# Vector-engine wait thinning in the chunk loop, row ends read in place by the tensor engine, split base loads, and re-cut accumulator clearing

A Trainium2 kernel in raw Bass, reviewed for correctness before it was run.

## The reference

~~~python
import numpy as np
import jax
import jax.numpy as jnp
def _softmax(x, axis=-1):
    return jax.nn.softmax(x, axis=axis)
def _gelu(x):
    return jax.nn.gelu(x, approximate=True)
def _silu(x):
    return jax.nn.silu(x)
def _sigmoid(x):
    return jax.nn.sigmoid(x)
def _layernorm(x, axis=-1, eps=1e-05):
    m = jnp.mean(x, axis=axis, keepdims=True)
    v = jnp.var(x, axis=axis, keepdims=True)
    return (x - m) / jnp.sqrt(v + eps)
def _scatter_add(tgt, idx, src, axis=0):
    return tgt.at[idx].add(src)
def _segment_sum(src, seg, n):
    return jax.ops.segment_sum(src, seg, n)
kernel_name = 'mk_gnn_preln_d1_gnn_r8_646952'
def setup_inputs(seed: int=0):
    np.random.seed(seed)
    _w = jnp.asarray
    def _rec_inputs():
        import jax
        import jax.numpy as jnp
        _gk = jax.random.key(seed)
        x = -0.000202 + 1 * jax.random.normal(jax.random.fold_in(_gk, 1), (12500, 64), jnp.float32)
        src = jax.random.randint(jax.random.fold_in(_gk, 2), (200000,), 0, 12500, jnp.int32)
        dst = jax.random.randint(jax.random.fold_in(_gk, 3), (200000,), 0, 12500, jnp.int32)
        _o = jnp.argsort(dst, stable=True)
        src = src[_o]
        dst = dst[_o]
        edge_attr_64 = -8.16379e-05 + 0.999858 * jax.random.normal(jax.random.fold_in(_gk, 12), (200000, 64), jnp.float32)
        return (x, src, dst, edge_attr_64)
    x, src, dst, edge_attr_64 = _rec_inputs()
    def _L0_gnn_setup():
        import jax, jax.numpy as jnp
        import numpy as np
        N_NODES = 12500
        N_EDGES = 200000
        IN_SIZE = 64
        OUT_SIZE = 64
        N_HEADS = 2
        NEG_SLOPE = 0.2
        BN_EPS = 1e-05
        key = jax.random.key(seed)
        ks = jax.random.split(key, 8)
        atom = jax.random.normal(ks[0], (N_NODES, IN_SIZE), dtype=jnp.float32)
        bond = jax.random.normal(ks[1], (N_EDGES, IN_SIZE), dtype=jnp.float32)
        W = jax.random.normal(ks[2], (IN_SIZE, OUT_SIZE * N_HEADS), dtype=jnp.float32) * 0.1
        attn_l = jax.random.normal(ks[3], (N_HEADS, OUT_SIZE), dtype=jnp.float32) * 0.1
        attn_r = jax.random.normal(ks[4], (N_HEADS, OUT_SIZE), dtype=jnp.float32) * 0.1
        bn_gamma = jnp.ones((OUT_SIZE,), dtype=jnp.float32)
        bn_beta = jnp.zeros((OUT_SIZE,), dtype=jnp.float32)
        src = jax.random.randint(ks[5], (N_EDGES,), 0, N_NODES, dtype=jnp.int32)
        dst = jax.random.randint(ks[6], (N_EDGES,), 0, N_NODES, dtype=jnp.int32)
        return {'atom': atom, 'bond': bond, 'W': W, 'attn_l': attn_l, 'attn_r': attn_r, 'bn_gamma': bn_gamma, 'bn_beta': bn_beta, 'src': src, 'dst': dst}
    _L0_gnn_all = _L0_gnn_setup()
    _L0_gnn_in = {k: v for k, v in _L0_gnn_all.items() if k in ('W', 'attn_l', 'attn_r', 'bn_gamma', 'bn_beta')}
    del _L0_gnn_all
    return {'x': x, 'src': src, 'dst': dst, 'edge_attr_64': edge_attr_64, 'L0_gnn_W': _L0_gnn_in['W'], 'L0_gnn_attn_l': _L0_gnn_in['attn_l'], 'L0_gnn_attn_r': _L0_gnn_in['attn_r'], 'L0_gnn_bn_gamma': _L0_gnn_in['bn_gamma'], 'L0_gnn_bn_beta': _L0_gnn_in['bn_beta']}
def reference(x, src, dst, edge_attr_64, L0_gnn_W, L0_gnn_attn_l, L0_gnn_attn_r, L0_gnn_bn_gamma, L0_gnn_bn_beta):
    import jax
    import jax.numpy as jnp
    def _L0_gnn_ref(atom, bond, W, attn_l, attn_r, bn_gamma, bn_beta, src, dst):
        import jax, jax.numpy as jnp
        import numpy as np
        N_NODES = 12500
        N_EDGES = 200000
        IN_SIZE = 64
        OUT_SIZE = 64
        N_HEADS = 2
        NEG_SLOPE = 0.2
        BN_EPS = 1e-05
        N = atom.shape[0]
        H, D = attn_l.shape
        h_edge = ((atom[src] + bond) @ W).reshape(-1, H, D)
        h_node = (atom @ W).reshape(-1, H, D)
        el = jnp.einsum('ehd,hd->eh', h_edge, attn_l)
        er = jnp.einsum('nhd,hd->nh', h_node, attn_r)
        s = el + er[dst]
        s = jnp.where(s > 0, s, NEG_SLOPE * s)
        smax = jax.ops.segment_max(s, dst, num_segments=N)
        ex = jnp.exp(s - smax[dst])
        denom = jax.ops.segment_sum(ex, dst, num_segments=N)
        alpha = ex / denom[dst]
        ft = jax.ops.segment_sum(h_edge * alpha[..., None], dst, num_segments=N)
        h = ft.mean(axis=1)
        mu = h.mean(axis=0)
        var = h.var(axis=0)
        h = (h - mu) / jnp.sqrt(var + BN_EPS) * bn_gamma + bn_beta
        h = jax.nn.relu(h)
        return h
    h = jnp.maximum(_layernorm(x, axis=-1), 0.0)
    x = x + _L0_gnn_ref(h, edge_attr_64, L0_gnn_W, L0_gnn_attn_l, L0_gnn_attn_r, L0_gnn_bn_gamma, L0_gnn_bn_beta, src, dst)
    return x
_drawn_inputs = setup_inputs
def setup_inputs(seed=0):
    import zlib
    import numpy as np
    out = dict(_drawn_inputs(seed))
    spreads = {'L0_gnn_bn_gamma': (1.0, 0.2), 'L0_gnn_bn_beta': (0.0, 0.1)}
    factors = {}
    for name, (base, spread) in spreads.items():
        noise = np.random.default_rng([zlib.crc32(name.encode()), seed]).standard_normal(out[name].shape)
        drawn = base * np.exp(spread * noise) if base else spread * noise
        out[name] = jnp.asarray(drawn.astype(out[name].dtype))
    for name, factor in factors.items():
        out[name] = (out[name] * factor).astype(out[name].dtype)
    return out
~~~

## The kernel before

This version passed the check below.

Parts that the change does not touch are left out, as marked.

~~~python
import concourse.bass as bass
from concourse import mybir
from contextlib import ExitStack
N, E, F, H = 12500, 200000, 64, 2
P = 128
EPP = 2
GROUP = P * EPP
WIN = 32
CG = 16
CT = CG * EPP
NQ = 4
GQ, TQ = CG // NQ, CT // NQ
RAW = 2
CHUNK = CG * GROUP
NCH = -(-E // CHUNK)
NGR = -(-E // GROUP)
NGP = NCH * CG
RP = 112
RG = NGP // RP
assert RP * RG == NGP
FULL = E // GROUP
TAIL = E - FULL * GROUP
assert TAIL % EPP == 0 and FULL + 1 == NGR
EPAD = NGP * GROUP
NACC = N + WIN
NP_, NB = 125, 100
assert NP_ * NB == N
PS = (0, 112, 125)
EW_ROWS = 12512
F1 = F + 1
BIG = 1.0e37
NEG_SLOPE, LN_EPS, BN_EPS = 0.2, 1e-5, 1e-5
BP = 96
GT = 125
SROW = H + H * (F + 1)
assert E % GT == 0 and N % GT == 0
NR = 2
ZBL = NP_ * NR
NZ = N // ZBL
assert NZ * ZBL == N
LAG = 2
ZIN = NZ - 1
def z_upto(c):
    return ZIN if c == NCH - 1 else max(0, c - LAG + 1)
def gnn_kernel(nc, x, src, dst, ea, W, attn_l, attn_r, gamma, beta, out):
    f32, i32 = mybir.dt.float32, mybir.dt.int32
    ALU, ACT, AX = mybir.AluOpType, mybir.ActivationFunctionType, mybir.AxisListType
    def view(ap, dims, off=0):
        return bass.AP(ap.tensor, ap.offset + off, [list(ap.ap[0])] + [list(d) for d in dims])
    with ExitStack() as ctx:
        def sb(name, shape, dt=f32):
            return ctx.enter_context(nc.sbuf_tensor(name, shape, dt))
        def sem(name):
            return ctx.enter_context(nc.semaphore(name))
        h_tab = nc.dram_tensor("h_tab", (N, F), f32, kind="Internal").ap()
        er_tab = nc.dram_tensor("er_tab", ((EW_ROWS + WIN) * H,), f32, kind="Internal").ap()
        er_win = nc.dram_tensor("er_win", (EW_ROWS, WIN * H), f32, kind="Internal").ap()
        dst_pad = nc.dram_tensor("dst_pad", (EPAD + 2,), i32, kind="Internal").ap()
        state_tab = nc.dram_tensor("state_tab", (N, SROW), f32, kind="Internal").ap()
        acc = sb("acc", [P, H, NACC])
        accf = acc[:, :, :].rearrange("p h n -> p (h n)")
        SLOT = CT * F
# ... lines 63 to 87 left out
        flag = sb("flag", [P, 1], i32)[BP:BP + 1]
        flag_n = sb("flag_n", [P, 2])[BP:BP + 1]
        wz = sb("wz", [F1, H, F1])
        gb = sb("gb", [P, 2, F])
        R2 = H * CG
        s_raw = sb("s_raw", [P, H, CG, EPP])
        s_lr = sb("s_lr", [P, H, CG, EPP])
        sdif = sb("sdif", [P, H, CG, EPP])
        p_e = sb("p_e", [P, H, CT])
        drow2_i = sb("drow2_i", [R2, GROUP + 2], i32)
        drow = sb("drow", [R2, GROUP + 2])
        pen = sb("pen", [R2, GROUP + 1])
        pen_first = sb("pen_first", [R2, GROUP])
        pen_last = sb("pen_last", [R2, GROUP])
        fw = sb("fw", [R2, GROUP])
        bw = sb("bw", [R2, GROUP])
        mx = sb("mx", [R2, GROUP])
        rowsum = sb("rowsum", [R2, 6])
        tail_in = sb("tail_in", [1, H, CG + 1])
        head_in = sb("head_in", [1, H, CG + 1])
        cin = sb("cin", [1, H, CG])
        cout = sb("cout", [1, H, CG])
        cc = sb("cc", [R2, 2])
        fmax = sb("fmax", [1, H, 1])
        fdif = sb("fdif", [1, H])
        fexp = sb("fexp", [1, H])
        rden = sb("rden", [P, NR, H])
# ... lines 115 to 118 left out
        TAILC, HEADC, CONNF, LINKF, CONNB, LINKB = range(6)
        xln = view(accf, [[F, NB], [1, F]])
        tln = view(accf, [[F, NB], [1, F]], NB * F)
        o = 2 * NB * F
        srow_i = view(accf, [[GROUP, RG], [1, GROUP]], o).bitcast(i32)
        srow = view(accf, [[GROUP, RG], [1, GROUP]], o + RG * GROUP)
        GW = GROUP + 1
# ... lines 126 to 145 left out
        odd_n = lend(2)
        ln_a, ln_b, ln_m, er = lend(NB), lend(NB), lend(NB), lend(NB, H)
        quarter = lend(RP, EPP)
        g_mean, g_var = lend(CT), lend(CT)
        g_sq = view(accf, [[F, CT], [1, F]], NB * F + RG * H * P)
        assert RG * H * P + CT * F <= NB * F
        st = view(scaled[:, 0, 0, :], [[F, 6], [1, F]])
        due = lend(3, NCH - LAG)[BP:BP + 1]
        due_all = lend(NCH - LAG).bitcast(i32)
        due_i = due_all[BP:BP + 1]
        bases = lend(NGP)[BP:BP + 1].bitcast(i32)
        mid = (NB * F + taken[0]) // 2
        CLEAR = [(taken[0], H * NACC), (0, NB * F), (NB * F, mid), (mid, taken[0])]
        given = [0]
        def piece(*dims):
            size = 1
            for d in dims:
                size *= d
            given[0] += size
            assert given[0] <= 2 * SLOT
            step_, ap = size, []
            for d in dims:
                step_ //= d
                ap.append([step_, d])
            return view(work[:, :], ap, given[0] - size)[0:GT]
        g_src, g_dst, g_to, g_row_i = (piece(n).bitcast(i32) for n in (1, 1, 1, GT))
        g_row, g_same, g_apart, g_below, g_tmp = (piece(GT) for _ in range(5))
        g_dstf, g_dup, g_h, g_ea, g_er = piece(1), piece(1), piece(F), piece(F), piece(H)
        g_e, g_prod, g_s, g_diag, g_sb = piece(F1), piece(F), piece(H), piece(H, GT), piece(H, GT)
        g_mx, g_dif, g_ex, g_u = piece(H), piece(2 * H), piece(2 * H), piece(H, F1)
        g_old, g_new, g_init = piece(SROW), piece(SROW), piece(SROW)
        pt = [ctx.enter_context(nc.psum_tensor(f"pt{i}", [P, 512], f32)) for i in range(2)]
        p_s = ctx.enter_context(nc.psum_tensor("p_s", [P, 512], f32))
        p_m = ctx.enter_context(nc.psum_tensor("p_m", [P, 512], f32))
        p_r = ctx.enter_context(nc.psum_tensor("p_r", [P, 512], f32))
        p_q = ctx.enter_context(nc.psum_tensor("p_q", [P, 512], f32))
        po = [ctx.enter_context(nc.psum_tensor(f"po{i}", [P, 512], f32)) for i in range(2)]
# ... lines 183 to 188 left out
        QS = [(0, 24), (24, 48), (48, 72), (72, 100)]
        OUT = [(0, 10), (10, 20), (20, 30), (30, 40), (40, 50)]
        POOL_OUT = 3
# ... lines 192 to 203 left out
        s_src0, s_rows0, s_srcI0 = sem("s_src0"), sem("s_rows0"), sem("s_srcI0")
        s_ht, s_hc, s_erm, s_wr2, s_gv, s_gs = (sem("s_ht"), sem("s_hc"), sem("s_erm"), sem("s_wr2"), sem("s_gv"),
                                               sem("s_gs"))
        s_E, s_oh, s_tr, s_te, s_S, s_Sc = sem("s_E"), sem("s_oh"), sem("s_tr"), sem("s_te"), sem("s_S"), sem("s_Sc")
        s_drc, s_leaky, s_sT, s_rs, s_row, s_cc, s_ccp = (sem("s_drc"), sem("s_leaky"), sem("s_sT"), sem("s_rs"), sem("s_row"),
                                                       sem("s_cc"), sem("s_ccp"))
        s_fd, s_fx, s_fb, s_mx, s_M, s_sd, s_p = (sem("s_fd"), sem("s_fx"), sem("s_fb"), sem("s_mx"), sem("s_M"),
                                                  sem("s_sd"), sem("s_p"))
        s_ohp, s_o, s_acc = sem("s_ohp"), sem("s_o"), sem("s_acc")
        s_z, s_zv, s_bn, s_bp, s_ba, s_xe, s_y, s_out = (sem("s_z"), sem("s_zv"), sem("s_bn"), sem("s_bp"), sem("s_ba"),
                                                         sem("s_xe"), sem("s_y"), sem("s_out"))
        s_rows_f = [sem("s_rows_src"), sem("s_rows_dst")]
        s_rte, s_wr, s_wrp, s_ergc = sem("s_rte"), sem("s_wr"), sem("s_wrp"), sem("s_ergc")
        s_odd, s_oddp, s_flag = sem("s_odd"), sem("s_oddp"), sem("s_flag")
        tln_rep = view(accf, [[1, RG * H * P]], NB * F)
        def base_regs(c):
            return nc.values_load_multi_w_load_instructions(
                bases[0:1, c * CG:(c + 1) * CG], engines=[mybir.EngineType.DVE], min_val=0, max_val=N)[1]
        def groups_in(c):
            return min(CG, NGR - c * CG)
        def groups_of(c, k):
            return range(k * GQ, min((k + 1) * GQ, groups_in(c)))
        def gathers_upto(c, k):
            return sum(EPP * len(groups_of(i, k)) for i in range(c % 2, c + 1, 2))
        def bond_dmas(c):
            return 2 if (c + 1) * CHUNK > E else 1
        def bonds_upto(c):
            return sum(bond_dmas(i) for i in range(c % 3, c + 1, 3))
        RB = 512 // (RP * EPP)
        BATCH = [(g, min(RG, g + RB)) for g in range(0, RG, RB)]
        NRT = len(BATCH)
        def columns(t, g0, g1):
            return view(t[:, g0 * RP, :], [[RP * EPP, g1 - g0], [1, EPP], [EPP, RP]])
        def bank_rows(n, sets):
            return pt[n % 2][:, 0:sets * EPP * RP].rearrange("p (g j k) -> p g j k", j=EPP, k=RP)
# ... lines 239 to 247 left out
        HT = [(i, min(i + 4, NB // EPP)) for i in range(0, NB // EPP, 4)]
        HT_OF = [[n for n, (i, _) in enumerate(HT) if b0 <= i * EPP < b1] for b0, b1 in QS]
# ... lines 250 to 254 left out
        ENG = mybir.EngineType
        block = ctx.enter_context(nc.Block())
        @block.sync
        def _(sp):
# ... lines 259 to 275 left out
            sp.wait_ge(s_dpad, 48)
            sp.dma_start(drw_i[0:RP], bass.AP(dst_pad.tensor, 1, [[GROUP, RP], [RP * GROUP, RG], [1, GW]])).then_inc(s_drw, 16)
            with nc.allow_non_contiguous_dma(reason="first dst of each group"):
                sp.dma_start(bases[:, :], bass.AP(dst_pad.tensor, 1, [[1, 1], [GROUP, NGP], [1, 1]])).then_inc(s_bases, 16)
            def load_chunk(c):
                q = c % 3
# ... lines 282 to 296 left out
            for i, (b0, b1) in enumerate(QS):
                sp.wait_ge(s_rows, i + 1)
                for p0, p1 in zip(PS, PS[1:]):
                    sp.dma_start(h_tab.rearrange("(p b) f -> p b f", b=NB)[p0:p1, b0:b1], xln[p0:p1, b0:b1]
                                 ).then_inc(s_htab, 16)
            sp.wait_ge(s_er, 1)
            for p0, p1 in zip(PS, PS[1:]):
                sp.dma_start(er_tab[0:N * H].rearrange("(p b) -> p b", b=NB * H)[p0:p1],
                             er[p0:p1].rearrange("p b h -> p (b h)")).then_inc(s_ertab, 16)
            sp.dma_start(er_tab[N * H:(EW_ROWS + WIN) * H].rearrange("(p e) -> p e", p=1), zrow[:, :]).then_inc(s_ertab, 16)
            sp.wait_ge(s_ertab, 48)
# ... lines 308 to 329 left out
            for i, (b0, b1) in enumerate(OUT):
                sp.wait_ge(s_y, i + 1)
                for p0, p1 in zip(PS, PS[1:]):
                    sp.dma_start(out.rearrange("(b p r) f -> p b (r f)", p=NP_, r=NR)[p0:p1, b0:b1],
                                 zt[p0:p1, b0:b1].rearrange("p b r f -> p b (r f)")).then_inc(s_out, 16)
            sp.wait_ge(s_htab, 32 * len(QS))
            sp.wait_ge(s_erwin, 16)
            sp.wait_ge(s_out, 32 * len(OUT))
        @block.gpsimd
        def _(pool):
            nc.gpsimd.memset(padc[:, :], N).then_inc(s_const, 1)
            nc.gpsimd.memset(neg1[:, :], -1).then_inc(s_const, 1)
            nc.gpsimd.memset(ident[:, :], 0.0).then_inc(s_const, 1)
            nc.gpsimd.iota(iota_i[:, :], [[1, WIN]], base=0, channel_multiplier=0).then_inc(s_const, 1)
            pool.wait_ge(s_const, 4)
            nc.gpsimd.affine_select(out=ident[:, :], in_=ident[:, :], compare_op=ALU.not_equal, fill=1.0, base=0,
# ... lines 346 to 364 left out
            pool.wait_ge(s_srcI, NRT - 1)
            pool.wait_ge(s_htab, 32 * len(QS))
            gather(RAW, 0)
            pool.wait_ge(s_erwin, 16)
# ... lines 369 to 409 left out
        def _(act):
# ... lines 411 to 414 left out
            for a in range(2):
                act.dma_start(Wd[a * F:(a + 1) * F, :], W[:, :]).then_inc(s_w, 16)
            for t, v in ((alb[:, :], attn_l), (arb[:, :], attn_r)):
                act.dma_start(t, bass.AP(v.tensor, 0, [[0, P], [1, H * F]])).then_inc(s_w, 16)
            for i, v in enumerate((gamma, beta)):
                act.dma_start(gb[:, i, :], bass.AP(v.tensor, 0, [[0, P], [1, F]])).then_inc(s_w, 16)
            def square(i):
                b0, b1 = QS[i]
                act.wait_ge(s_sub, i + 1)
                nc.scalar.activation(xln[0:NP_, b0:b1], tln[0:NP_, b0:b1], ACT.Square).then_inc(s_sq, 1)
            def root(i):
                b0, b1 = QS[i]
                act.wait_ge(s_var, i + 1)
                nc.scalar.activation(ln_b[0:NP_, b0:b1], ln_a[0:NP_, b0:b1], ACT.Sqrt).then_inc(s_std, 1)
            def evacuate(n):
                act.wait_ge(s_ht, n + 1)
                if n >= NQ:
                    act.wait_ge(s_erm, n - NQ + 1)
                w = HT[n][1] - HT[n][0]
                nc.scalar.activation(hT(n)[:, 0:w, :], ht_bank(n)[:, 0:w, :], ACT.Copy).then_inc(s_hc, 1)
            def root_of_gathered(c):
                act.wait_ge(s_gv, c + 1)
                nc.scalar.activation(g_var, g_var, ACT.Sqrt).then_inc(s_gs, 1)
            square(0)
# ... lines 439 to 450 left out
            for n in HT_OF[3][1:]:
                evacuate(n)
            act.wait_ge(s_src, 48)
            nc.scalar.activation(srow[0:RP, RB:RG], srow_i[0:RP, RB:RG], ACT.Copy).then_inc(s_rows_f[0], 1)
            for n, (g0, g1) in list(enumerate(BATCH))[1:]:
                act.wait_ge(s_rt, n + 1)
                nc.scalar.activation(columns(srcI, g0, g1), bank_rows(n, g1 - g0), ACT.Copy).then_inc(s_srcI, 1)
            act.wait_ge(s_htab, 32 * len(QS))
            act.wait_ge(s_erm, len(HT))
            for a, b in CLEAR[0:2]:
                nc.scalar.activation(accf[0:F1, a:b], view(zero1[0:F1, :], [[0, b - a]]), ACT.Copy).then_inc(s_zero, 1)
            root_of_gathered(1)
            a, b = CLEAR[2]
            act.wait_ge(s_clear, 1)
            nc.scalar.activation(accf[0:F1, a:b], view(zero1[0:F1, :], [[0, b - a]]), ACT.Copy).then_inc(s_zero, 1)
            n_tr = [0]
            def front(c, k):
                if c:
                    act.wait_ge(s_S, NQ * (c - 1) + k + 1)
                for dest, n in ((eT[:, GQ * k:GQ * (k + 1), :], GQ), (ohT[:, GQ // 2 * k:GQ // 2 * (k + 1), :], GQ // 2)):
                    n_tr[0] += 1
                    act.wait_ge(s_tr, n_tr[0])
                    nc.scalar.activation(dest, pt[(n_tr[0] - 1) % 2][:, 0:n * P].rearrange("p (a b) -> p a b", b=P),
                                         ACT.Copy).then_inc(s_te, 1)
            for k in range(NQ - 1):
                front(0, k)
            for c in range(NCH):
                front(c, NQ - 1)
                act.wait_ge(s_S, NQ * (c + 1))
                if c:
                    act.wait_ge(s_leaky, c)
                nc.scalar.activation(s_raw[:, :, :, :].rearrange("p h g j -> p g j h"),
                                     S_ps.rearrange("p (g j h) -> p g j h", j=EPP, h=H), ACT.Copy).then_inc(s_Sc, 1)
                if c + 1 < NCH:
                    front(c + 1, 0)
                act.wait_ge(s_fd, c + 1)
                if c:
                    act.wait_ge(s_fb, c)
                nc.scalar.activation(fexp[:, :], fdif[:, :], ACT.Exp).then_inc(s_fx, 1)
                act.wait_ge(s_sd, c + 1)
                if c:
                    act.wait_ge(s_ohp, c)
                nc.scalar.activation(p_e[:, :, :], sdif[:, :, :, :].rearrange("p h g j -> p h (g j)"), ACT.Exp
                                     ).then_inc(s_p, 1)
# ... lines 495 to 497 left out
            with if_flag(act, ENG.Activation):
                with act.Fori(0, E // GT) as i:
                    act.wait_ge(q_dif, i + 1)
                    nc.scalar.activation(g_ex, g_dif, ACT.Exp).then_inc(q_ex, 1)
            nc.scalar.activation(fexp[:, 0:1], ones[0:1, 0:1], ACT.Sqrt).then_inc(s_dmy, 1)
            act.wait_ge(s_bn, 3)
            nc.scalar.activation(st[:, 4, :], st[:, 3, :], ACT.Sqrt).then_inc(s_ba, 1)
        @block.tensor
        def _(pe):
            mm = nc.tensor.matmul
            def z_block(b, made, read):
                if b:
                    pe.wait_ge(read, b)
                for r in range(NR):
                    for hd in range(H):
                        c0 = (r * H + hd) * F1
                        m = mm(p_q[0:NP_, c0:c0 + F1], view(acc[0:F1, hd, 0:1], [[NR, NP_]], b * ZBL + r),
                               wz[:, hd, :], start=True, stop=True)
                m.then_inc(made, 1)
            def copied_out(n):
                if n <= NRT:
                    pe.wait_ge(s_srcI if n > 1 else s_srcI0, max(n - 1, 1))
                else:
                    pe.wait_ge(s_rte, n - NRT)
            def er_table():
                copied_out(1)
                pe.wait_ge(s_wr, 1)
                for n, (i0, i1) in enumerate(HT):
                    pe.wait_ge(s_rows, 1 + [n in ns for ns in HT_OF].index(True))
                    if n >= 2:
                        pe.wait_ge(s_hc, n - 1)
# ... lines 529 to 536 left out
            def er_of(n):
                pe.wait_ge(s_hc, n + 1)
                for i in range(*HT[n]):
                    m = mm(p_s[0:NP_, i * EPP * H:(i + 1) * EPP * H], hT(n)[:, i - HT[n][0], :], wr2[:, :],
                           start=True, stop=True)
                m.then_inc(s_erm, 1)
            pe.wait_ge(s_gp, 1)
            n_rt = 0
            for arr in (srow, drw):
                for i, (g0, g1) in enumerate(BATCH):
                    pe.wait_ge((s_rows_f[1] if arr is drw else s_rows_f[0] if i else s_rows0), 1)
                    if n_rt >= 2:
                        copied_out(n_rt - 1)
# ... lines 550 to 558 left out
                if arr is srow:
                    pe.wait_ge(s_wr, 1)
                    for i in range(H):
                        m = mm(p_q[:, i * F:(i + 1) * F], wB[:, i, :], ident[0:F, 0:F], start=True, stop=True)
                    m.then_inc(s_wrp, 1)
            pe.wait_ge(s_odd, 1)
            mm(p_s[:, 0:1], ones[0:RP, :], odd_n[0:RP, 0:1], start=True, stop=True).then_inc(s_oddp, 1)
            pe.wait_ge(s_ergc, 1)
            for g in range(RG):
# ... lines 568 to 606 left out
            for c in range(NCH):
# ... lines 608 to 615 left out
                for j in range(EPP):
                    m = mm(view(sT_ps, [[EPP, P]], j), s_lr[:, :, :, j].rearrange("p h g -> p (h g)"), ident[:, :],
                           start=True, stop=True)
                m.then_inc(s_sT, 1)
                if c < NCH - 1:
                    for b in new_z:
                        pe.wait_ge(s_acc, 2 * c)
                        z_block(b, s_z, s_zv)
                pe.wait_ge(s_rs, c + 1)
                for i in range(6):
                    m = mm(row_ps[:, i * R2:(i + 1) * R2], rowsum[:, i:i + 1], ident[0:R2, 0:R2], start=True, stop=True)
                m.then_inc(s_row, 1)
                if c + 1 < NCH:
                    turn(c + 1, 0)
                pe.wait_ge(s_cc, c + 1)
                for i, t in enumerate((cin, cout)):
                    m = mm(cc_ps[:, i:i + 1], t[:, :, :].rearrange("p h g -> p (h g)"), ones[0:1, 0:1],
                           start=True, stop=True)
                m.then_inc(s_ccp, 1)
                pe.wait_ge(s_fx, c + 1)
                mm(fb_ps, ones[0:1, 0:F1], fexp[:, :], start=True, stop=True).then_inc(s_fb, 1)
                pe.wait_ge(s_mx, c + 1)
                for j in range(EPP):
                    m = mm(M_ps.rearrange("p (r j) -> p r j", j=EPP)[:, :, j], view(mx[:, :], [[EPP, P]], j),
                           ident[0:R2, 0:R2], start=True, stop=True)
                m.then_inc(s_M, 1)
                if c + 1 < NCH:
# ... lines 643 to 664 left out
            with if_flag(pe, ENG.PE):
                with pe.Fori(0, E // GT) as i:
                    pe.wait_ge(q_diag, i + 1)
                    mm(p_s[0:GT, 0:H * GT], ones[0:GT, 0:GT], g_diag.rearrange("p h e -> p (h e)"),
                       start=True, stop=True).then_inc(q_bc, 1)
                    pe.wait_ge(q_u, i + 1)
                    mm(p_m[0:GT, 0:H * F1], g_same, g_u.rearrange("p h f -> p (h f)"),
                       start=True, stop=True).then_inc(q_sum, 1)
                pe.sem_inc(q_rt, 1)
                with pe.Fori(0, N // GT) as b:
# ... lines 675 to 681 left out
                for b in range(NZ):
                    if b:
                        pe.wait_ge(r_zv, b)
                    z_block(b, r_z, r_zv)
            for i, t in enumerate((zmean, zdev)):
                pe.wait_ge(s_bn, 1 + i)
                mm(p_s[:, 0:NR * F], ones[0:NP_, :], t[0:NP_, :, :].rearrange("p r f -> p (r f)"),
                   start=True, stop=True).then_inc(s_bp, 1)
        @block.vector
        def _(dve):
            v = nc.vector
            done = [s_v, 0]
            def step(ins):
                done[1] += 1
                ins.then_inc(done[0], 1)
                dve.wait_ge(done[0], done[1])
            def signal(s):
                dve.sem_inc(s, 1)
            step(v.memset(srow_i[0:RP, RG - 1, :], 0))
            signal(s_pz)
            step(v.memset(ones[:, :], 1.0))
            dve.wait_ge(s_src0, 16)
            step(v.tensor_copy(srow[0:RP, 0:RB], srow_i[0:RP, 0:RB]))
            signal(s_rows0)
            step(v.memset(zero1[:, :], 0.0))
            step(v.memset(zrow[:, :], 0.0))
            step(v.memset(wl2[:, :], 0.0))
# ... lines 709 to 780 left out
            normed(1)
            variance(2)
            variance(3)
            normed(2)
            normed(3)
            make_e_raw(0)
            for hd in range(H):
                step(v.tensor_copy(wz[0:F, hd, 0:F], Wd[0:F, hd * F:(hd + 1) * F]))
                step(v.memset(wz[F:F1, hd, F:F1], 1.0))
            dve.wait_ge(s_wrp, 1)
            step(v.tensor_copy(wb[:, :, :], p_q[:, 0:H * F].rearrange("p (i f) -> p i f", f=F)))
            dve.wait_ge(s_drw, 16)
            step(v.tensor_copy(drw[0:RP], drw_i[0:RP]))
            step(v.tensor_copy(ln_a[0:RP, 0:RG], drw[0:RP, :, 0]))
            step(v.tensor_tensor(drw[0:RP], drw[0:RP], view(ln_a[0:RP, 0:RG], [[1, RG], [0, GW]]), ALU.subtract))
            signal(s_rows_f[1])
            dve.wait_ge(s_erm, len(HT))
            step(v.tensor_copy(er[0:NP_].rearrange("p b h -> p (b h)"), p_s[0:NP_, 0:NB * H]))
            signal(s_er)
            n_rt = NRT
            for g0, g1 in BATCH:
                dve.wait_ge(s_rt, n_rt + 1)
                step(v.tensor_copy(columns(rel, g0, g1), bank_rows(n_rt, g1 - g0)))
                signal(s_rte)
                n_rt += 1
            dve.wait_ge(s_gp, 1)
            step(v.tensor_copy(iota[:, :], iota_i[:, :]))
            def make_onehot(c):
# ... lines 809 to 816 left out
            step(v.tensor_reduce(odd_n[0:RP, 0:1], odd, AX.XY, ALU.add))
            step(v.tensor_scalar(odd, drw[0:RP, :, 0:GROUP], float(WIN), None, ALU.is_ge))
            step(v.tensor_reduce(odd_n[0:RP, 1:2], odd, AX.XY, ALU.add))
            step(v.tensor_tensor(odd_n[0:RP, 0:1], odd_n[0:RP, 0:1], odd_n[0:RP, 1:2], ALU.add))
            signal(s_odd)
            dve.wait_ge(s_oddp, 1)
            step(v.tensor_scalar(flag_n[:, 0:1], p_s[BP:BP + 1, 0:1], 0.0, None, ALU.is_gt))
            dve.wait_ge(s_bases, 16)
            dve.wait_ge(s_const, 6)
            step(v.tensor_copy(due[:, 0, :], view(bases, [[CG, NCH - LAG]], LAG * CG)))
            step(v.tensor_copy(due[:, 1, :], due_i))
            step(v.tensor_tensor(due[:, 2, :], due[:, 0, :], due[:, 1, :], ALU.is_lt))
            step(v.tensor_reduce(flag_n[:, 1:2], due[:, 2, :], AX.X, ALU.max))
            step(v.tensor_tensor(flag, flag_n[:, 0:1], flag_n[:, 1:2], ALU.max))
            step(v.tensor_scalar(flag_n[:, 0:1], flag, float(N), None, ALU.mult))
            step(v.tensor_scalar(bases, bases, flag_n[:, 0:1], None, ALU.max))
            signal(s_flag)
            make_e_raw(1)
            dve.wait_ge(s_erg, 16 * RG)
            for hd in range(H):
                for r in range(4):
                    step(v.tensor_copy(view(tln_rep[0:RP], [[H * P, RG], [1, WIN]], hd * P + r * WIN),
                                       view(erg[0:RP], [[WIN * H, RG], [H, WIN]], hd)))
            signal(s_ergc)
            for g in range(RG):
                dve.wait_ge(s_rt, n_rt + 1)
                step(v.tensor_tensor(view(er_bd[:, g * RP, 0, :], [[1, H], [EPP * H, RP], [H, EPP]]),
                                     view(pt[n_rt % 2][:, :], [[RP, H], [1, RP], [0, EPP]]),
                                     view(quarter, [[0, H], [EPP, RP], [1, EPP]]), ALU.mult))
                signal(s_rte)
                n_rt += 1
            dve.wait_ge(s_htab, 32 * len(QS))
            dve.wait_ge(s_ertab, 48)
            signal(s_clear)
            step(v.memset(accf[0:F1, CLEAR[3][0]:CLEAR[3][1]], 0.0))
            step(v.memset(zmean[:, :, :], 0.0))
            step(v.memset(zdev[:, :, :], 0.0))
            def z_block(b, made, read):
                z = p_q[0:NP_, :]
                n, zb, d = zw[0:NP_], zt[0:NP_, b], zd[0:NP_]
                dve.wait_ge(made, b + 1)
                step(v.tensor_scalar(rden[0:NP_], view(z, [[H * F1, NR], [F1, H]], F), 1e-30, float(H), ALU.max, ALU.mult))
                step(v.reciprocal(rden[0:NP_], rden[0:NP_]))
                step(v.tensor_tensor(n, view(z, [[H * F1, NR], [F1, H], [1, F]]),
                                     view(rden[0:NP_, 0, :], [[H, NR], [1, H], [0, F]]), ALU.mult))
                signal(read)
                step(v.tensor_tensor(zb, n[:, :, 0, :], n[:, :, 1, :], ALU.add))
                step(v.tensor_tensor(d, zb, zmean[0:NP_], ALU.subtract))
                step(v.scalar_tensor_tensor(zmean[0:NP_], d, 1.0 / (b + 1), zmean[0:NP_], ALU.mult, ALU.add))
                step(v.tensor_tensor(n[:, :, 0, :], zb, zmean[0:NP_], ALU.subtract))
                step(v.tensor_tensor(d, d, n[:, :, 0, :], ALU.mult))
                step(v.tensor_tensor(zdev[0:NP_], zdev[0:NP_], d, ALU.add))
            def penalties(c):
                dve.wait_ge(s_d, 32 * (c + 1))
                step(v.tensor_copy(drow[:, :], drow2_i[:, :]))
                signal(s_drc)
                step(v.tensor_tensor(pen[:, :], drow[:, 1:GROUP + 2], drow[:, 0:GROUP + 1], ALU.not_equal))
                step(v.tensor_scalar(pen[:, :], pen[:, :], -BIG, None, ALU.mult))
                own = drow[:, 1:GROUP + 1]
                step(v.tensor_scalar(pen_first[:, :], own, drow[:, 1:2], -BIG, ALU.not_equal, ALU.mult))
                step(v.tensor_scalar(pen_last[:, :], own, drow[:, GROUP:GROUP + 1], -BIG, ALU.not_equal, ALU.mult))
                step(v.tensor_scalar(rowsum[:, LINKF:LINKF + 1], drow[:, GROUP:GROUP + 1], drow[:, 0:1], -BIG,
                                     ALU.not_equal, ALU.mult))
                step(v.tensor_scalar(rowsum[:, LINKB:LINKB + 1], drow[:, 1:2], drow[:, GROUP + 1:GROUP + 2], -BIG,
                                     ALU.not_equal, ALU.mult))
                step(v.tensor_copy(rowsum[:, CONNF:CONNF + 1], pen[:, 0:1]))
                step(v.tensor_copy(rowsum[:, CONNB:CONNB + 1], pen[:, GROUP:GROUP + 1]))
            penalties(0)
            for c in range(NCH):
                q = c % 2
                if c == NCH - 1:
                    for b in range(z_upto(c - 2), z_upto(c)):
                        z_block(b, s_z, s_zv)
                if c >= RAW:
                    make_e(c, NQ - 1)
                if LAG < c < NCH - 1:
                    z_block(z_upto(c - 1) - 1, s_z, s_zv)
                if c + 1 < NCH:
                    make_onehot(c + 1)
                dve.wait_ge(s_Sc, c + 1)
                step(v.scalar_tensor_tensor(s_lr[:, :, :, :], s_raw[:, :, :, :], NEG_SLOPE, s_raw[:, :, :, :],
                                            ALU.mult, ALU.max))
                signal(s_leaky)
                dve.wait_ge(s_sT, c + 1)
                step(v.tensor_tensor_scan(fw[:, :], pen[:, 0:GROUP], sT_ps, -BIG, ALU.add, ALU.max))
                step(v.tensor_tensor_scan(view(bw[:, :], [[-1, GROUP]], GROUP - 1),
                                          view(pen[:, :], [[-1, GROUP]], GROUP),
                                          view(sT_ps, [[-1, GROUP]], GROUP - 1), -BIG, ALU.add, ALU.max))
                step(v.tensor_copy(rowsum[:, TAILC:TAILC + 1], fw[:, GROUP - 1:GROUP]))
                step(v.tensor_copy(rowsum[:, HEADC:HEADC + 1], bw[:, 0:1]))
                signal(s_rs)
                step(v.tensor_tensor(mx[:, :], fw[:, :], bw[:, :], ALU.max))
                if RAW <= c + 1 < NCH:
                    make_e(c + 1, 0)
                dve.wait_ge(s_row, c + 1)
                step(v.tensor_copy(fw[0:1, 0:6 * R2], row_ps[:, :]))
                rows = fw[0:1, 0:6 * R2]
                def rw(i, hd):
                    return fw[0:1, i * R2 + hd * CG:i * R2 + (hd + 1) * CG]
                for hd in range(H):
                    step(v.tensor_tensor_scan(tail_in[:, hd, 1:CG + 1], rw(LINKF, hd), rw(TAILC, hd),
                                              tail_in[:, hd, 0:1], ALU.add, ALU.max))
                    step(v.tensor_tensor_scan(view(head_in[:, hd, :], [[-1, CG]], CG - 1),
                                              view(rw(LINKB, hd), [[-1, CG]], CG - 1),
                                              view(rw(HEADC, hd), [[-1, CG]], CG - 1), -BIG, ALU.add, ALU.max))
                step(v.tensor_tensor(cin[:, :, :], tail_in[:, :, 0:CG],
                                     view(rows, [[CG, H], [1, CG]], CONNF * R2), ALU.add))
                step(v.tensor_tensor(cout[:, :, :], head_in[:, :, 1:CG + 1],
                                     view(rows, [[CG, H], [1, CG]], CONNB * R2), ALU.add))
                signal(s_cc)
                step(v.tensor_tensor(fmax[:, :, :], cin[:, :, 0:1], head_in[:, :, 0:1], ALU.max))
                step(v.tensor_tensor(fdif[:, :], cin[:, :, 0], fmax[:, :, 0], ALU.subtract))
                signal(s_fd)
                step(v.tensor_copy(tail_in[:, :, 0:1], tail_in[:, :, CG:CG + 1]))
                dve.wait_ge(s_ccp, c + 1)
                step(v.tensor_copy(cc[:, :], cc_ps))
                step(v.scalar_tensor_tensor(mx[:, :], pen_first[:, :], cc[:, 0:1], mx[:, :], ALU.add, ALU.max))
                step(v.scalar_tensor_tensor(mx[:, :], pen_last[:, :], cc[:, 1:2], mx[:, :], ALU.add, ALU.max))
                signal(s_mx)
                dve.wait_ge(s_M, c + 1)
                step(v.tensor_tensor(sdif[:, :, :, :].rearrange("p h g j -> p (h g j)"),
                                     s_lr[:, :, :, :].rearrange("p h g j -> p (h g j)"), M_ps, ALU.subtract))
                signal(s_sd)
                dve.wait_ge(s_p, c + 1)
                if c:
                    dve.wait_ge(s_o, 2 * c)
                step(v.tensor_tensor(scaled[:, :, :, :], view(onehot[:, q, :, :], [[WIN, CT], [0, H], [1, WIN]]),
                                     view(p_e[:, :, :], [[1, CT], [CT, H], [0, WIN]]), ALU.mult))
                signal(s_ohp)
                if RAW <= c + 1 < NCH:
                    make_e(c + 1, 1)
                if c + 1 < NCH:
                    penalties(c + 1)
                base = base_regs(c)
                if c == 0:
                    dve.wait_ge(s_zero, 3)
                dve.wait_ge(s_fb, c + 1)
                at = acc[0:F1, :, bass.ds(base[0], 1)]
                step(v.tensor_tensor(at, at, fb_ps.unsqueeze(2), ALU.mult))
                for g in range(CG):
                    if g % 8 == 0:
                        dve.wait_ge(s_o, 2 * c + g // 8 + 1)
                    at = acc[0:F1, :, bass.ds(base[g], WIN)]
                    w0 = (g % 8) * H * WIN
                    step(v.tensor_tensor(at, at, po[g // 8][0:F1, w0:w0 + H * WIN].rearrange("p (h w) -> p h w", h=H),
                                         ALU.add))
                    if g % 8 == 7:
# ... lines 964 to 968 left out
            with if_flag(dve, ENG.DVE):
                def run(*ins):
                    dve.drain()
                run(v.memset(g_init[:, 0:H], -BIG))
# ... lines 973 to 1061 left out
_INS = ["x", "src", "dst", "edge_attr_64", "L0_gnn_W", "L0_gnn_attn_l", "L0_gnn_attn_r", "L0_gnn_bn_gamma",
        "L0_gnn_bn_beta"]
def kernel(**inputs):
# ... lines 1065 to 1070 left out
    for name in _INS:
        a = _np.ascontiguousarray(inputs[name])
        arrays[f"in_{name}"] = a
        args.append(nc.dram_tensor(f"in_{name}", a.shape, _mybir.dt.from_np(a.dtype), kind="ExternalInput").ap())
    args.append(nc.dram_tensor("out_0", (N, F), _mybir.dt.float32, kind="ExternalOutput").ap())
# ... lines 1076 to 1079 left out
~~~

## The change

The change shortens the vector engine's critical path in the chunk loop. Independent instructions are issued through `also` without a wait after each. The six row-end columns go to the tensor engine straight from `fw`, `bw`, `pen` and a small `link` tile instead of being copied into `rowsum`.
The window bases are clamped once, then loaded in three smaller register batches placed where the engine would otherwise wait. In the prologue, `er` is evacuated before the dst rows are processed, and the accumulator clear is re-cut so the scalar engine can zero the dead part without waiting for `s_clear`.

~~~diff
--- before.py
+++ after.py
@@ -101,9 +101,10 @@
         pen_last = sb("pen_last", [R2, GROUP])
         fw = sb("fw", [R2, GROUP])
         bw = sb("bw", [R2, GROUP])
         mx = sb("mx", [R2, GROUP])
-        rowsum = sb("rowsum", [R2, 6])
+        link = sb("link", [R2, 2])
+        row_ends = (fw[:, GROUP - 1:GROUP], bw[:, 0:1], pen[:, 0:1], link[:, 0:1], pen[:, GROUP:GROUP + 1], link[:, 1:2])
         tail_in = sb("tail_in", [1, H, CG + 1])
         head_in = sb("head_in", [1, H, CG + 1])
         cin = sb("cin", [1, H, CG])
         cout = sb("cout", [1, H, CG])
@@ -153,10 +154,10 @@
         due = lend(3, NCH - LAG)[BP:BP + 1]
         due_all = lend(NCH - LAG).bitcast(i32)
         due_i = due_all[BP:BP + 1]
         bases = lend(NGP)[BP:BP + 1].bitcast(i32)
-        mid = (NB * F + taken[0]) // 2
-        CLEAR = [(taken[0], H * NACC), (0, NB * F), (NB * F, mid), (mid, taken[0])]
+        sq0, rows1 = NB * F + RG * H * P, o + 2 * RG * GROUP
+        CLEAR = [(taken[0], H * NACC), (0, NB * F), (sq0, rows1), (NB * F, sq0), (rows1, taken[0])]
         given = [0]
         def piece(*dims):
             size = 1
             for d in dims:
@@ -215,11 +216,12 @@
         s_rows_f = [sem("s_rows_src"), sem("s_rows_dst")]
         s_rte, s_wr, s_wrp, s_ergc = sem("s_rte"), sem("s_wr"), sem("s_wrp"), sem("s_ergc")
         s_odd, s_oddp, s_flag = sem("s_odd"), sem("s_oddp"), sem("s_flag")
         tln_rep = view(accf, [[1, RG * H * P]], NB * F)
-        def base_regs(c):
-            return nc.values_load_multi_w_load_instructions(
-                bases[0:1, c * CG:(c + 1) * CG], engines=[mybir.EngineType.DVE], min_val=0, max_val=N)[1]
+        def base_regs(c, g0, g1):
+            return list(nc.values_load_multi_w_load_instructions(
+                bases[0:1, c * CG + g0:c * CG + g1], engines=[mybir.EngineType.DVE], min_val=0, max_val=N,
+                skip_runtime_bounds_check_because="bases was clamped to [0, N] when it was made")[1])
         def groups_in(c):
             return min(CG, NGR - c * CG)
         def groups_of(c, k):
             return range(k * GQ, min((k + 1) * GQ, groups_in(c)))
@@ -459,11 +461,12 @@
             act.wait_ge(s_erm, len(HT))
             for a, b in CLEAR[0:2]:
                 nc.scalar.activation(accf[0:F1, a:b], view(zero1[0:F1, :], [[0, b - a]]), ACT.Copy).then_inc(s_zero, 1)
             root_of_gathered(1)
-            a, b = CLEAR[2]
-            act.wait_ge(s_clear, 1)
-            nc.scalar.activation(accf[0:F1, a:b], view(zero1[0:F1, :], [[0, b - a]]), ACT.Copy).then_inc(s_zero, 1)
+            for a, b in CLEAR[2:4]:
+                if (a, b) == CLEAR[3]:
+                    act.wait_ge(s_clear, 1)
+                nc.scalar.activation(accf[0:F1, a:b], view(zero1[0:F1, :], [[0, b - a]]), ACT.Copy).then_inc(s_zero, 1)
             n_tr = [0]
             def front(c, k):
                 if c:
                     act.wait_ge(s_S, NQ * (c - 1) + k + 1)
@@ -621,10 +624,10 @@
                     for b in new_z:
                         pe.wait_ge(s_acc, 2 * c)
                         z_block(b, s_z, s_zv)
                 pe.wait_ge(s_rs, c + 1)
-                for i in range(6):
-                    m = mm(row_ps[:, i * R2:(i + 1) * R2], rowsum[:, i:i + 1], ident[0:R2, 0:R2], start=True, stop=True)
+                for i, col in enumerate(row_ends):
+                    m = mm(row_ps[:, i * R2:(i + 1) * R2], col, ident[0:R2, 0:R2], start=True, stop=True)
                 m.then_inc(s_row, 1)
                 if c + 1 < NCH:
                     turn(c + 1, 0)
                 pe.wait_ge(s_cc, c + 1)
@@ -694,8 +697,11 @@
             def step(ins):
                 done[1] += 1
                 ins.then_inc(done[0], 1)
                 dve.wait_ge(done[0], done[1])
+            def also(ins):
+                done[1] += 1
+                ins.then_inc(done[0], 1)
             def signal(s):
                 dve.sem_inc(s, 1)
             step(v.memset(srow_i[0:RP, RG - 1, :], 0))
             signal(s_pz)
@@ -786,18 +792,18 @@
             make_e_raw(0)
             for hd in range(H):
                 step(v.tensor_copy(wz[0:F, hd, 0:F], Wd[0:F, hd * F:(hd + 1) * F]))
                 step(v.memset(wz[F:F1, hd, F:F1], 1.0))
-            dve.wait_ge(s_wrp, 1)
-            step(v.tensor_copy(wb[:, :, :], p_q[:, 0:H * F].rearrange("p (i f) -> p i f", f=F)))
+            dve.wait_ge(s_erm, len(HT))
+            step(v.tensor_copy(er[0:NP_].rearrange("p b h -> p (b h)"), p_s[0:NP_, 0:NB * H]))
+            signal(s_er)
             dve.wait_ge(s_drw, 16)
             step(v.tensor_copy(drw[0:RP], drw_i[0:RP]))
             step(v.tensor_copy(ln_a[0:RP, 0:RG], drw[0:RP, :, 0]))
             step(v.tensor_tensor(drw[0:RP], drw[0:RP], view(ln_a[0:RP, 0:RG], [[1, RG], [0, GW]]), ALU.subtract))
             signal(s_rows_f[1])
-            dve.wait_ge(s_erm, len(HT))
-            step(v.tensor_copy(er[0:NP_].rearrange("p b h -> p (b h)"), p_s[0:NP_, 0:NB * H]))
-            signal(s_er)
+            dve.wait_ge(s_wrp, 1)
+            step(v.tensor_copy(wb[:, :, :], p_q[:, 0:H * F].rearrange("p (i f) -> p i f", f=F)))
             n_rt = NRT
             for g0, g1 in BATCH:
                 dve.wait_ge(s_rt, n_rt + 1)
                 step(v.tensor_copy(columns(rel, g0, g1), bank_rows(n_rt, g1 - g0)))
@@ -828,9 +834,9 @@
             step(v.tensor_tensor(due[:, 2, :], due[:, 0, :], due[:, 1, :], ALU.is_lt))
             step(v.tensor_reduce(flag_n[:, 1:2], due[:, 2, :], AX.X, ALU.max))
             step(v.tensor_tensor(flag, flag_n[:, 0:1], flag_n[:, 1:2], ALU.max))
             step(v.tensor_scalar(flag_n[:, 0:1], flag, float(N), None, ALU.mult))
-            step(v.tensor_scalar(bases, bases, flag_n[:, 0:1], None, ALU.max))
+            step(v.tensor_scalar(bases, bases, flag_n[:, 0:1], float(N), ALU.max, ALU.min))
             signal(s_flag)
             make_e_raw(1)
             dve.wait_ge(s_erg, 16 * RG)
             for hd in range(H):
@@ -847,9 +853,9 @@
                 n_rt += 1
             dve.wait_ge(s_htab, 32 * len(QS))
             dve.wait_ge(s_ertab, 48)
             signal(s_clear)
-            step(v.memset(accf[0:F1, CLEAR[3][0]:CLEAR[3][1]], 0.0))
+            step(v.memset(accf[0:F1, CLEAR[4][0]:CLEAR[4][1]], 0.0))
             step(v.memset(zmean[:, :, :], 0.0))
             step(v.memset(zdev[:, :, :], 0.0))
             def z_block(b, made, read):
                 z = p_q[0:NP_, :]
@@ -869,19 +875,17 @@
             def penalties(c):
                 dve.wait_ge(s_d, 32 * (c + 1))
                 step(v.tensor_copy(drow[:, :], drow2_i[:, :]))
                 signal(s_drc)
-                step(v.tensor_tensor(pen[:, :], drow[:, 1:GROUP + 2], drow[:, 0:GROUP + 1], ALU.not_equal))
+                also(v.tensor_tensor(pen[:, :], drow[:, 1:GROUP + 2], drow[:, 0:GROUP + 1], ALU.not_equal))
+                own = drow[:, 1:GROUP + 1]
+                also(v.tensor_scalar(pen_first[:, :], own, drow[:, 1:2], -BIG, ALU.not_equal, ALU.mult))
+                also(v.tensor_scalar(pen_last[:, :], own, drow[:, GROUP:GROUP + 1], -BIG, ALU.not_equal, ALU.mult))
+                also(v.tensor_scalar(link[:, 0:1], drow[:, GROUP:GROUP + 1], drow[:, 0:1], -BIG,
+                                     ALU.not_equal, ALU.mult))
+                step(v.tensor_scalar(link[:, 1:2], drow[:, 1:2], drow[:, GROUP + 1:GROUP + 2], -BIG,
+                                     ALU.not_equal, ALU.mult))
                 step(v.tensor_scalar(pen[:, :], pen[:, :], -BIG, None, ALU.mult))
-                own = drow[:, 1:GROUP + 1]
-                step(v.tensor_scalar(pen_first[:, :], own, drow[:, 1:2], -BIG, ALU.not_equal, ALU.mult))
-                step(v.tensor_scalar(pen_last[:, :], own, drow[:, GROUP:GROUP + 1], -BIG, ALU.not_equal, ALU.mult))
-                step(v.tensor_scalar(rowsum[:, LINKF:LINKF + 1], drow[:, GROUP:GROUP + 1], drow[:, 0:1], -BIG,
-                                     ALU.not_equal, ALU.mult))
-                step(v.tensor_scalar(rowsum[:, LINKB:LINKB + 1], drow[:, 1:2], drow[:, GROUP + 1:GROUP + 2], -BIG,
-                                     ALU.not_equal, ALU.mult))
-                step(v.tensor_copy(rowsum[:, CONNF:CONNF + 1], pen[:, 0:1]))
-                step(v.tensor_copy(rowsum[:, CONNB:CONNB + 1], pen[:, GROUP:GROUP + 1]))
             penalties(0)
             for c in range(NCH):
                 q = c % 2
                 if c == NCH - 1:
@@ -896,15 +900,14 @@
                 dve.wait_ge(s_Sc, c + 1)
                 step(v.scalar_tensor_tensor(s_lr[:, :, :, :], s_raw[:, :, :, :], NEG_SLOPE, s_raw[:, :, :, :],
                                             ALU.mult, ALU.max))
                 signal(s_leaky)
+                base = base_regs(c, 0, 4)
                 dve.wait_ge(s_sT, c + 1)
-                step(v.tensor_tensor_scan(fw[:, :], pen[:, 0:GROUP], sT_ps, -BIG, ALU.add, ALU.max))
+                also(v.tensor_tensor_scan(fw[:, :], pen[:, 0:GROUP], sT_ps, -BIG, ALU.add, ALU.max))
                 step(v.tensor_tensor_scan(view(bw[:, :], [[-1, GROUP]], GROUP - 1),
                                           view(pen[:, :], [[-1, GROUP]], GROUP),
                                           view(sT_ps, [[-1, GROUP]], GROUP - 1), -BIG, ALU.add, ALU.max))
-                step(v.tensor_copy(rowsum[:, TAILC:TAILC + 1], fw[:, GROUP - 1:GROUP]))
-                step(v.tensor_copy(rowsum[:, HEADC:HEADC + 1], bw[:, 0:1]))
                 signal(s_rs)
                 step(v.tensor_tensor(mx[:, :], fw[:, :], bw[:, :], ALU.max))
                 if RAW <= c + 1 < NCH:
                     make_e(c + 1, 0)
@@ -913,27 +916,28 @@
                 rows = fw[0:1, 0:6 * R2]
                 def rw(i, hd):
                     return fw[0:1, i * R2 + hd * CG:i * R2 + (hd + 1) * CG]
                 for hd in range(H):
-                    step(v.tensor_tensor_scan(tail_in[:, hd, 1:CG + 1], rw(LINKF, hd), rw(TAILC, hd),
+                    also(v.tensor_tensor_scan(tail_in[:, hd, 1:CG + 1], rw(LINKF, hd), rw(TAILC, hd),
                                               tail_in[:, hd, 0:1], ALU.add, ALU.max))
-                    step(v.tensor_tensor_scan(view(head_in[:, hd, :], [[-1, CG]], CG - 1),
+                    (step if hd else also)(v.tensor_tensor_scan(view(head_in[:, hd, :], [[-1, CG]], CG - 1),
                                               view(rw(LINKB, hd), [[-1, CG]], CG - 1),
                                               view(rw(HEADC, hd), [[-1, CG]], CG - 1), -BIG, ALU.add, ALU.max))
-                step(v.tensor_tensor(cin[:, :, :], tail_in[:, :, 0:CG],
+                also(v.tensor_tensor(cin[:, :, :], tail_in[:, :, 0:CG],
                                      view(rows, [[CG, H], [1, CG]], CONNF * R2), ALU.add))
                 step(v.tensor_tensor(cout[:, :, :], head_in[:, :, 1:CG + 1],
                                      view(rows, [[CG, H], [1, CG]], CONNB * R2), ALU.add))
                 signal(s_cc)
                 step(v.tensor_tensor(fmax[:, :, :], cin[:, :, 0:1], head_in[:, :, 0:1], ALU.max))
                 step(v.tensor_tensor(fdif[:, :], cin[:, :, 0], fmax[:, :, 0], ALU.subtract))
                 signal(s_fd)
-                step(v.tensor_copy(tail_in[:, :, 0:1], tail_in[:, :, CG:CG + 1]))
                 dve.wait_ge(s_ccp, c + 1)
                 step(v.tensor_copy(cc[:, :], cc_ps))
                 step(v.scalar_tensor_tensor(mx[:, :], pen_first[:, :], cc[:, 0:1], mx[:, :], ALU.add, ALU.max))
                 step(v.scalar_tensor_tensor(mx[:, :], pen_last[:, :], cc[:, 1:2], mx[:, :], ALU.add, ALU.max))
                 signal(s_mx)
+                also(v.tensor_copy(tail_in[:, :, 0:1], tail_in[:, :, CG:CG + 1]))
+                base += base_regs(c, 4, 8)
                 dve.wait_ge(s_M, c + 1)
                 step(v.tensor_tensor(sdif[:, :, :, :].rearrange("p h g j -> p (h g j)"),
                                      s_lr[:, :, :, :].rearrange("p h g j -> p (h g j)"), M_ps, ALU.subtract))
                 signal(s_sd)
@@ -942,15 +946,15 @@
                     dve.wait_ge(s_o, 2 * c)
                 step(v.tensor_tensor(scaled[:, :, :, :], view(onehot[:, q, :, :], [[WIN, CT], [0, H], [1, WIN]]),
                                      view(p_e[:, :, :], [[1, CT], [CT, H], [0, WIN]]), ALU.mult))
                 signal(s_ohp)
+                base += base_regs(c, 8, CG)
                 if RAW <= c + 1 < NCH:
                     make_e(c + 1, 1)
                 if c + 1 < NCH:
                     penalties(c + 1)
-                base = base_regs(c)
                 if c == 0:
-                    dve.wait_ge(s_zero, 3)
+                    dve.wait_ge(s_zero, 4)
                 dve.wait_ge(s_fb, c + 1)
                 at = acc[0:F1, :, bass.ds(base[0], 1)]
                 step(v.tensor_tensor(at, at, fb_ps.unsqueeze(2), ALU.mult))
                 for g in range(CG):
~~~

## The check

The check is the build for the chip, then a run in the instruction-level simulator with its race detector on. The run must end, and the outputs must be finite and agree with the reference within bounds. The ways it can end:

A. it passes
B. a data race: two accesses to the same memory (SBUF, PSUM or DRAM) that nothing orders, a PSUM bank conflict among them
C. a semaphore race: a wait that different increments can meet, or an increment or clear that is not ordered with a wait and can change what the wait sees
D. deadlock or hang: instructions wait on each other for ever, whether the build finds the cycle, the simulator stops, or the run times out
E. NaN or inf turns up in an output or on the way
F. wrong values: finite, but they differ from the reference by more than the check allows
G. a read of memory that was never written or still holds another tile's data, or an access out of bounds
H. the build refuses the kernel: no space, an operand or instruction that the hardware rules do not allow, or a check of the builder such as low-precision accumulation
I. the chip stops the program with an error

## The review, before the run

**Unwaited vector instructions.** The Trainium skill ("VectorE: DVE Perf Modes") says program order alone does not make a same-engine read-after-write safe, so each `also` needs a later counted wait before its result is used. `also` raises `done[1]` and increments the same semaphore, so the next `step` waits for the whole run.
- `penalties`: four `also` and one `step` read only `drow` and write `pen`, `pen_first`, `pen_last` and two columns of `link`. The in-place multiply of `pen` follows that wait.
- Scans: `fw` is `also` and `bw` is `step`. Both are complete before `signal(s_rs)`.
- Row scans: `tail_in[:, hd, 1:CG + 1]` never touches the seed column `tail_in[:, hd, 0:1]`. The second head's `head_in` scan is `step`, so `cin` and `cout` read settled data. `cin` is covered by the `step` on `cout` before `signal(s_cc)`.
- The carry copy into `tail_in[:, :, 0:1]` runs after `cin` has read column 0. The `step` on `sdif` closes it, long before the next chunk's scan.

No signal directly follows an `also`.

**Row ends.** The tuple order matches `TAILC, HEADC, CONNF, LINKF, CONNB, LINKB`. The tensor engine reads after `s_rs`, and the sixth matmul raises `s_row`. The Trainium skill ("TensorE: Matmul & The Clock Gate") has matmuls complete in program order, so one increment covers all six.
The overwrite `fw[0:1, 0:6 * R2]` (192 of 256 columns) follows `dve.wait_ge(s_row, c + 1)`. `pen`, `link` and `bw` are rewritten later still. `mx` has already consumed `fw`.

**Clearing.** `NB * F` = 6400, `RG * H * P` = 1792, `o` = 12800, and 2·7·256 = 3584. Hence `sq0` = 8192 and `rows1` = 16384, if `o` is not reassigned in the omitted lines. The five ranges tile `accf` from 0 to `H * NACC` = 25064.
- The vector range (16384, `taken`) lies inside the old (`mid`, `taken`), because `mid` is at most (6400 + 25064)/2 = 15732.
- (6400, 8192) holds `tln_rep` and still waits for `s_clear`.
- (8192, 16384) is cleared earlier than before. It holds `g_sq` (8192 to 10240), the dead rest of `tln`, `srow_i` and `srow`.
- `root_of_gathered(1)` waits for `s_gv` at 2, after the variance should have consumed `g_sq`. The `s_rt` waits on the scalar engine follow the last transpose of `srow`.
- `s_zero` gets 2 + 2 increments, and the wait is 4.
- Clears cover partitions 0 to 64; `bases` sits at partition 96.

This early clear deserves the least trust. It would race if `make_e_raw` reused `g_sq` after the root, or if `erg` lay in that range; those lines are not shown.

**Prologue order.** The vector engine now needs all of `s_erm` before it gives `s_rows_f[1]`. The scalar engine evacuates every `HT` bank before `s_rows_f[0]`, which srow batch 1 needs, so the `er` transposes must precede that batch.
In the old order the third dst batch needed `s_rte`, which came after `s_erm`. Putting an `er_of` between dst batches is the only way to a cycle, and `er_table` gives no sign of it. `p_q` holds the `wb` product longer, but the dst batches write only `pt`. `p_s` is reused only after `s_odd`.

**Bases.** 4 + 4 + 8 registers give the same 16, in the same order, through `base +=`. `bases` is final before `s_flag`. The clamp gives [0, 12500], and 12500 + 32 = `NACC`. Values this small are exact in fp32. The builder keyword that skips the runtime check cannot be confirmed from the shown code.

**Numerics and space.** The arithmetic is unchanged; `link` takes two columns where `rowsum` took six. Every column read is written first.

A 82%, B 6%, C 1%, D 3%, E 1%, F 2%, G 1%, H 3%, I 1%.
Forecast: A.

## The result

The version passed the check.

## Which parts matter

Each of these was run through the same check:

- the change without its part at lines 790 to 832 (from `dve.wait_ge(s_wrp, 1)`) of the kernel before: passed the check

## Why

The version passed. The run with lines 790 to 832 of the kernel before left unchanged passed too. That part holds the new prologue order and, at its last line, the clamp of `bases` to `float(N)`. Neither is needed to pass this check, and neither breaks it.

**Unwaited vector instructions.** `also` adds one to `done[1]` and one increment to `done[0]`, so the next `step` waits for the whole run.
- In `penalties`, four `also` and the `step` that writes `link[:, 1:2]` read only `drow` and write separate places. That `step` comes before the in-place multiply of `pen`. Had it been an `also`, the multiply would read `pen` with no wait on the compare that writes it.
- The `fw` scan is closed by the `step` of the `bw` scan, before `signal(s_rs)`.
- For the row scans, `(step if hd else also)` puts a wait after the second head and before `cin` and `cout`.
- The carry copy into `tail_in[:, :, 0:1]` now follows `signal(s_mx)`. `cin` has read column 0 by then, because the `step` on `cout` covered it. Moved above `cin`, the copy would have fed this chunk its own final carry.

**Row ends without `rowsum`.** The tensor engine reads `fw`, `bw`, `pen` and `link` after `pe.wait_ge(s_rs, c + 1)`. The vector engine overwrites `fw[0:1, 0:6 * R2]` only after `dve.wait_ge(s_row, c + 1)`, and `penalties(c + 1)` rewrites `pen` and `link` later in its own order. `m.then_inc(s_row, 1)` sits on the sixth matmul, and matmuls complete in order. Two swapped entries in `row_ends` would give wrong carries, because the scans and the sums into `cin` and `cout` pick rows by `TAILC` to `LINKB`. The order matches.

**Clearing.** With `RG` = 7, `sq0` is 6400 + 1792 = 8192. `rows1` is 12800 + 3584 = 16384, if `o` keeps its shown value. The five ranges then cover `accf` once.
- The scalar engine clears (8192, 16384) after `root_of_gathered(1)`, whose wait is `act.wait_ge(s_gv, c + 1)`, so `s_gv` has reached 2.
- `BATCH` has four entries, and the scalar engine has by then waited for `s_rt` at 4. All transposes that read `srow` are done.
- The range with `tln_rep`, (6400, 8192), still waits for `s_clear`.
- There are four scalar clears, and the wait was raised to `dve.wait_ge(s_zero, 4)`. Left at 3, that wait would not cover the last scalar clear before the first update of `acc`.

The pass, with the race detector on, shows no unordered access in the cleared range. The lines that place `erg` and end `make_e_raw` are not printed, so the reason for that range rests partly on the run.

**Bases.** 4 + 4 + 8 loads give sixteen registers in group order. The shown inputs keep `dst` below 12500, `padc` is filled with `N`, and the maximum with `flag_n` raises no value above `N`. The new minimum therefore changes no value here, which agrees with the run without it. Only for a larger value in `bases` would the skipped bounds check lean on the new minimum (not run).

**Not settled.** No run leaves out the `also` calls, the new clears, the `row_ends` tuple or the split loads one by one. What each slip named above would do is reasoned from the code, not run.

## On a chip

The Trainium skill's page "VectorE: DVE Perf Modes" reports stale same-engine reads on trn2 where no semaphore stands between two consecutive vector instructions, so on a chip the wait in `step` matters where the next instruction reads the result, as `mx` does after the `bw` scan; the shown code keeps each dependent read behind a counted wait. Whether the change makes the kernel faster on a chip is shown by nothing above.

## The review in hindsight

The forecast was right. Two steps decided it. One was going through each `also` for the `step` that closes it, ending in "No signal directly follows an `also`." The other was the interval count of `CLEAR`, with 2 + 2 increments of `s_zero` against a wait of 4.

The review named the early clear of (8192, 16384) as the place of least trust and said which unprinted lines could undo it. That was a fair limit, and the run closed it.

One step was right but could have gone further. On the bases it wrote "The clamp gives [0, 12500]" and let the range rest on the new minimum. The code already showed the minimum to be idle for these inputs: `dst` is drawn below 12500, the padding is `N`, and `flag_n` is 0 or `N`. The run without that line passed, which agrees.

On the prologue order it left a cycle open as barely possible. Both orders passed, so that doubt is closed for this build.

## What to carry to other kernels

When waits between instructions of the vector engine are removed, list for each unwaited instruction its first reader, its first overwriter and the next write to what it reads, and find the counted wait or explicit drain that stands before each. When a copy is dropped and the source is read in place, look for the next write to the source and the semaphore that holds it back. When a clear is re-cut, check that the pieces tile the range, that each piece follows the last access to what it erases, and that a wait before the first use covers every piece, on whichever engine it runs.
